# Weight staging of the feed-forward phase cut along shared/expert boundaries and spread over the token blocks, with the tail of the mixer's store moved to the sync queue

A Trainium2 kernel in raw Bass, reviewed for correctness before it was run.

## The reference

~~~python
import numpy as np
import jax
import jax.numpy as jnp
def _softmax(x, axis=-1):
    return jax.nn.softmax(x, axis=axis)
def _gelu(x):
    return jax.nn.gelu(x, approximate=True)
def _silu(x):
    return jax.nn.silu(x)
def _sigmoid(x):
    return jax.nn.sigmoid(x)
def _layernorm(x, axis=-1, eps=1e-05):
    m = jnp.mean(x, axis=axis, keepdims=True)
    v = jnp.var(x, axis=axis, keepdims=True)
    return (x - m) / jnp.sqrt(v + eps)
def _scatter_add(tgt, idx, src, axis=0):
    return tgt.at[idx].add(src)
def _segment_sum(src, seg, n):
    return jax.ops.segment_sum(src, seg, n)
kernel_name = 'mk_vit_tower_d1_tok_img768_r4_e8acd8'
def setup_inputs(seed: int=0):
    np.random.seed(seed)
    _w = jnp.asarray
    def _rec_inputs():
        import jax
        import jax.numpy as jnp
        _rk = jax.random.key(seed)
        x = -0.000356955 + 1 * jax.random.normal(jax.random.fold_in(_rk, 1), (64, 3, 224, 224), jnp.float32)
        return x
    x = _rec_inputs()
    def _L0_tok_setup():
        import jax, jax.numpy as jnp
        import numpy as np
        P = 16
        PW = P // 2 + 1
        EMBED = 192
        C_IN = 3
        NUM_PATCHES = 196
        key = jax.random.key(seed)
        ks = jax.random.split(key, 7)
        B, H, W = (128, 224, 224)
        in_feat = C_IN * P * PW
        return {'x': jax.random.normal(ks[0], (B, C_IN, H, W), dtype=jnp.float32), 'freq_weight_h': jnp.ones((P,), dtype=jnp.float32), 'freq_weight_w': jnp.ones((PW,), dtype=jnp.float32), 'proj_w': jax.random.normal(ks[1], (EMBED, in_feat), dtype=jnp.float32) / np.sqrt(in_feat), 'proj_b': jnp.zeros((EMBED,), dtype=jnp.float32), 'cls_token': jax.random.normal(ks[2], (1, 1, EMBED), dtype=jnp.float32), 'position_embeddings': jax.random.normal(ks[3], (1, NUM_PATCHES + 1, EMBED), dtype=jnp.float32)}
    _L0_tok_all = _L0_tok_setup()
    _L0_tok_in = {k: v for k, v in _L0_tok_all.items() if k in ('freq_weight_h', 'freq_weight_w', 'proj_w', 'proj_b', 'cls_token', 'position_embeddings')}
    del _L0_tok_all
    def _L0_attn_setup():
        import jax, jax.numpy as jnp
        import numpy as np
        BATCH, L, D, N = (8, 512, 192, 64)
        key = jax.random.key(seed)
        k_u, k_ar, k_ai, k_b, k_c, k_d = jax.random.split(key, 6)
        u = jax.random.normal(k_u, (BATCH, L, D), dtype=jnp.float32)
        A_re = -(0.5 + jax.random.uniform(k_ar, (D, N), dtype=jnp.float32))
        A_im = jax.random.normal(k_ai, (D, N), dtype=jnp.float32)
        B_mat = jax.random.normal(k_b, (D, N), dtype=jnp.float32)
        C_mat = jax.random.normal(k_c, (D, N), dtype=jnp.float32)
        delta = 0.001 + 0.1 * jax.random.uniform(k_d, (D,), dtype=jnp.float32)
        return {'u': u, 'A_re': A_re, 'A_im': A_im, 'B_mat': B_mat, 'C_mat': C_mat, 'delta': delta}
    _L0_attn_all = _L0_attn_setup()
    _L0_attn_in = {k: v for k, v in _L0_attn_all.items() if k in ('A_re', 'A_im', 'B_mat', 'C_mat', 'delta')}
    del _L0_attn_all
    def _L0_ffn_setup():
        import jax, jax.numpy as jnp
        import numpy as np
        B, S, D = (4, 256, 192)
        E = 8
        H = 192
        HS = 768
        TOPK_ROUTED = 2
        key = jax.random.key(seed)
        ks = jax.random.split(key, 10)
        w = lambda k, shape: jax.random.normal(k, shape, dtype=jnp.float32) * 0.02
        return {'x': jax.random.normal(ks[0], (B, S, D), dtype=jnp.float32), 'router_w': w(ks[1], (D, E)), 'w_gate': w(ks[2], (E, D, H)), 'w_up': w(ks[3], (E, D, H)), 'w_down': w(ks[4], (E, H, D)), 'ws_gate': w(ks[5], (D, HS)), 'ws_up': w(ks[6], (D, HS)), 'ws_down': w(ks[7], (HS, D)), 'sg_w': w(ks[8], (D, 1)), 'sg_b': jnp.zeros((1,), jnp.float32)}
    _L0_ffn_all = _L0_ffn_setup()
    _L0_ffn_in = {k: v for k, v in _L0_ffn_all.items() if k in ('router_w', 'w_gate', 'w_up', 'w_down', 'ws_gate', 'ws_up', 'ws_down', 'sg_w', 'sg_b')}
    del _L0_ffn_all
    return {'x': x, 'L0_tok_freq_weight_h': _L0_tok_in['freq_weight_h'], 'L0_tok_freq_weight_w': _L0_tok_in['freq_weight_w'], 'L0_tok_proj_w': _L0_tok_in['proj_w'], 'L0_tok_proj_b': _L0_tok_in['proj_b'], 'L0_tok_cls_token': _L0_tok_in['cls_token'], 'L0_tok_position_embeddings': _L0_tok_in['position_embeddings'], 'L0_attn_A_re': _L0_attn_in['A_re'], 'L0_attn_A_im': _L0_attn_in['A_im'], 'L0_attn_B_mat': _L0_attn_in['B_mat'], 'L0_attn_C_mat': _L0_attn_in['C_mat'], 'L0_attn_delta': _L0_attn_in['delta'], 'L0_ffn_router_w': _L0_ffn_in['router_w'], 'L0_ffn_w_gate': _L0_ffn_in['w_gate'], 'L0_ffn_w_up': _L0_ffn_in['w_up'], 'L0_ffn_w_down': _L0_ffn_in['w_down'], 'L0_ffn_ws_gate': _L0_ffn_in['ws_gate'], 'L0_ffn_ws_up': _L0_ffn_in['ws_up'], 'L0_ffn_ws_down': _L0_ffn_in['ws_down'], 'L0_ffn_sg_w': _L0_ffn_in['sg_w'], 'L0_ffn_sg_b': _L0_ffn_in['sg_b']}
def reference(x, L0_tok_freq_weight_h, L0_tok_freq_weight_w, L0_tok_proj_w, L0_tok_proj_b, L0_tok_cls_token, L0_tok_position_embeddings, L0_attn_A_re, L0_attn_A_im, L0_attn_B_mat, L0_attn_C_mat, L0_attn_delta, L0_ffn_router_w, L0_ffn_w_gate, L0_ffn_w_up, L0_ffn_w_down, L0_ffn_ws_gate, L0_ffn_ws_up, L0_ffn_ws_down, L0_ffn_sg_w, L0_ffn_sg_b):
    import jax
    import jax.numpy as jnp
    def _L0_tok_ref(x, freq_weight_h, freq_weight_w, proj_w, proj_b, cls_token, position_embeddings):
        import jax, jax.numpy as jnp
        import numpy as np
        P = 16
        PW = P // 2 + 1
        EMBED = 192
        C_IN = 3
        NUM_PATCHES = 196
        B, C, H, W = x.shape
        nH, nW = (H // P, W // P)
        N = nH * nW
        xp = x.reshape(B, C, nH, P, nW, P).transpose(0, 1, 2, 4, 3, 5).reshape(B, C, N, P, P)
        xf = jnp.fft.rfft2(xp, norm='ortho').real
        xf = xf * freq_weight_h[:, None] * freq_weight_w[None, :]
        xf = xf.transpose(0, 2, 1, 3, 4).reshape(B, N, C * P * PW)
        x_proj = xf @ proj_w.T + proj_b
        cls = jnp.broadcast_to(cls_token, (B, 1, EMBED))
        out = jnp.concatenate([cls, x_proj], axis=1) + position_embeddings
        return out
    def _L0_attn_ref(u, A_re, A_im, B_mat, C_mat, delta):
        import jax, jax.numpy as jnp
        import numpy as np
        BATCH, L, D, N = (8, 512, 192, 64)
        A = (A_re + 1j * A_im).astype(jnp.complex64)
        dA = delta[:, None].astype(jnp.complex64) * A
        A_bar = jnp.exp(dA)
        B_bar = (A_bar - 1.0) / A * B_mat.astype(jnp.complex64)
        seq_len = u.shape[1]
        ell = jnp.arange(seq_len, dtype=jnp.float32)
        vand = jnp.exp(dA[:, :, None] * ell[None, None, :])
        coef = C_mat.astype(jnp.complex64) * B_bar
        K = jnp.einsum('dn,dnl->dl', coef, vand)
        nfft = 2 * seq_len
        Kf = jnp.fft.fft(K, n=nfft, axis=-1)
        u_dl = jnp.transpose(u, (0, 2, 1)).astype(jnp.complex64)
        uf = jnp.fft.fft(u_dl, n=nfft, axis=-1)
        y = jnp.fft.ifft(uf * Kf[None, :, :], axis=-1)[..., :seq_len].real
        return jnp.transpose(y, (0, 2, 1))
    def _L0_ffn_ref(x, router_w, w_gate, w_up, w_down, ws_gate, ws_up, ws_down, sg_w, sg_b):
        import jax, jax.numpy as jnp
        import numpy as np
        B, S, D = (4, 256, 192)
        E = 8
        H = 192
        HS = 768
        TOPK_ROUTED = 2
        probs = jax.nn.softmax(x @ router_w, axis=-1)
        gates, idx = jax.lax.top_k(probs, TOPK_ROUTED)
        gates = gates / jnp.sum(gates, axis=-1, keepdims=True)
        n_exp = router_w.shape[1]
        dense_g = jnp.sum(jax.nn.one_hot(idx, n_exp, dtype=x.dtype) * gates[..., None], axis=-2)
        g = jax.nn.silu(jnp.einsum('bsd,edh->bseh', x, w_gate))
        u = jnp.einsum('bsd,edh->bseh', x, w_up)
        expert_out = jnp.einsum('bseh,ehd->bsed', g * u, w_down)
        routed = jnp.einsum('bse,bsed->bsd', dense_g, expert_out)
        shared = jax.nn.silu(x @ ws_gate) * (x @ ws_up) @ ws_down
        alpha = jax.nn.sigmoid(x @ sg_w + sg_b)
        return alpha * shared + (1.0 - alpha) * routed
    h = _L0_tok_ref(x, L0_tok_freq_weight_h, L0_tok_freq_weight_w, L0_tok_proj_w, L0_tok_proj_b, L0_tok_cls_token, L0_tok_position_embeddings)
    h = h + _L0_attn_ref(_layernorm(h, axis=-1), L0_attn_A_re, L0_attn_A_im, L0_attn_B_mat, L0_attn_C_mat, L0_attn_delta)
    h = h + _L0_ffn_ref(_layernorm(h, axis=-1), L0_ffn_router_w, L0_ffn_w_gate, L0_ffn_w_up, L0_ffn_w_down, L0_ffn_ws_gate, L0_ffn_ws_up, L0_ffn_ws_down, L0_ffn_sg_w, L0_ffn_sg_b)
    return h
_drawn_inputs = setup_inputs
def setup_inputs(seed=0):
    import zlib
    import numpy as np
    out = dict(_drawn_inputs(seed))
    spreads = {'L0_tok_freq_weight_h': (1.0, 0.2),
     'L0_tok_freq_weight_w': (1.0, 0.2),
     'L0_tok_proj_b': (0.0, 0.1)}
    factors = {'L0_ffn_router_w': 8.0,
     'L0_ffn_w_gate': 8.0,
     'L0_ffn_w_up': 8.0,
     'L0_ffn_w_down': 8.0,
     'L0_ffn_ws_gate': 8.0,
     'L0_ffn_ws_up': 8.0,
     'L0_ffn_ws_down': 8.0,
     'L0_ffn_sg_w': 8.0}
    for name, (base, spread) in spreads.items():
        noise = np.random.default_rng([zlib.crc32(name.encode()), seed]).standard_normal(out[name].shape)
        drawn = base * np.exp(spread * noise) if base else spread * noise
        out[name] = jnp.asarray(drawn.astype(out[name].dtype))
    for name, factor in factors.items():
        out[name] = (out[name] * factor).astype(out[name].dtype)
    return out
~~~

## The kernel before

This version passed the check below.

Parts that the change does not touch are left out, as marked.

~~~python
from contextlib import ExitStack
import numpy as np
import concourse.bass as bass
from concourse import mybir
F32 = mybir.dt.float32
F16 = mybir.dt.float16
U32 = mybir.dt.uint32
ALU = mybir.AluOpType
ACT = mybir.ActivationFunctionType
B, C, IMG, P = 64, 3, 224, 16
SIDE = IMG // P
NPATCH = SIDE * SIDE
HALF = NPATCH // 2
SEQ = NPATCH + 1
D = 192
DH = D // 2
KH, KW = P, P // 2 + 1
NFREQ = KH * KW
FCH = NFREQ // 2
NST = 64
E, HE, HS = 8, 192, 768
EPS = 1e-5
SCALE = 16.0
GI = 4
NG = B // GI
GT = GI * NPATCH
ROWS = 128
NX = 18
KA, KB = 15, 14
KL = KA * KB
CG = 8
NCG = D // CG
TC = NPATCH
DQ = DH // 2
SKIP = KL - SEQ
RW = SKIP + 1 + HALF + TC
AREA = max(3 * 2 * KA * DH, 4 * C * GT, NPATCH * DQ)
NTOK = B * SEQ
BT, NT = 512, 4
LAST_NT = 3
NBLK = NTOK // BT + 1
LAST_START = NTOK - LAST_NT * 128
FIRST_IMAGES = -(-2 * BT // SEQ)
NSH = HS // 128
XW = 2 * D
RX = XW + 8
W_SHARED = 4 * HS + NSH * D
W_EXPERT = 4 * HE + 2 * D
W_COLS = W_SHARED + E * W_EXPERT
UNIT = BT
CAP = NTOK + UNIT
FILL = E * CAP
NFILL = 3
XROWS = FILL + NFILL * UNIT
OUT_ROWS = NTOK + UNIT
NU = 60
MAX_UNITS = 2 * NTOK // UNIT + E
MIN_UNITS = -(-2 * NTOK // UNIT)
# ... lines 59 to 85 left out
def prepare(nc, io, u, w, area, scratch):
    taps, resid, mixed = scratch
    with ExitStack() as ctx:
        def sb(name, shape, dt=F32):
            return ctx.enter_context(nc.sbuf_tensor(name, shape, dt))
        def sem(name):
            return ctx.enter_context(nc.semaphore(name))
# ... lines 93 to 129 left out
        psw = ctx.enter_context(nc.psum_tensor("psw", [128, 2, 512], F32))
        psk = ctx.enter_context(nc.psum_tensor("psk", [128, 6, 512], F32))
# ... lines 132 to 141 left out
        def _(sp):
# ... lines 143 to 157 left out
            with nc.allow_non_contiguous_dma(reason="one tap of each channel"):
                for n in range(2):
                    for q in range(2):
                        rows = taps[n * DH:(n + 1) * DH, KL - 1, :].rearrange("(g q c) k -> q g c k", q=2, c=CG // 2)
                        dst = k0[:, n * DH + q * DQ:n * DH + (q + 1) * DQ, :]
                        sp.dma_start(dst.rearrange("p (g c) k -> p g c k", c=CG // 2),
                                     rows[q:q + 1]).then_inc(k0_in, 16)
            sp.wait_ge(hc_ready, 1)
            sp.dma_start(resid.rearrange("(b l) d -> l b d", l=SEQ)[0:1],
# ... lines 167 to 212 left out
        def _(dve):
# ... lines 214 to 265 left out
            tt(cf[:, 1], q[:, 2], v[:, 0], ALU.mult)
            def powers(t, first):
                nc.vector.memset(t[:, :, 0], 0.0)
                step(nc.vector.tensor_copy(t[:, :, 1], first))
# ... lines 270 to 287 left out
            nc.vector.scalar_tensor_tensor(out=zp[:, 1].rearrange("p d a -> p a d"), in0=sr[:, 1, ::-1], scalar=-1.0, in1=si[:, 0, ::-1],
                                           op0=ALU.mult, op1=ALU.subtract).then_inc(powers_ready, 1)
            dve.wait_ge(crs_ready, 1)
            step(nc.vector.tensor_scalar(uc[:], hc[:], cmv[:, 0:1], crs[:], ALU.subtract, ALU.mult))
            step(nc.vector.tensor_copy(ucs[:, :, 0], uc[:]))
            nc.vector.tensor_tensor(ucs[:, :, 1], uc[:], ucs[:, :, 0], ALU.subtract).then_inc(ucs_ready, 1)
            dve.wait_ge(wps_ready, 1)
            nc.vector.tensor_scalar(wf[:, 0:2], psw[:, 0, 0:2 * D].rearrange("p (c e) -> p c e", c=2), SCALE, None,
# ... lines 296 to 306 left out
            step(nc.vector.tensor_copy(ks[:, :, :, 0], kf))
            nc.vector.tensor_tensor(ks[:, :, :, 1], kf, ks[:, :, :, 0], ALU.subtract).then_inc(split_ready, 1)
            dve.wait_ge(k0_in, 64)
            tt(k0f[:], k0[:, :, 0], k0[:, :, 1], ALU.add)
            nc.vector.scalar_tensor_tensor(out=yc[:], in0=k0f[:], scalar=1.0 / SCALE, in1=uc[0:1, :],
                                           op0=ALU.mult, op1=ALU.mult).then_inc(yc_ready, 1)
def embed(nc, io, u, w, area, resid):
    with ExitStack() as ctx:
        def sb(name, shape, dt=F32):
            return ctx.enter_context(nc.sbuf_tensor(name, shape, dt))
        def sem(name):
            return ctx.enter_context(nc.semaphore(name))
# ... lines 319 to 339 left out
        ps = ctx.enter_context(nc.psum_tensor("ps", [HALF, 2 * GI, 512], F32))
# ... lines 341 to 345 left out
        PAIRS = NG // 2
        def low_u(engine, queue, done, n, g):
            queue.wait_ge(s["uh_ready"], g + 1)
            for k in range(2):
                last = engine.tensor_tensor(u[n][0:HALF, k, :, 1, bass.ds(GI * g, GI)],
                                            un[:, :, k, n * DH:(n + 1) * DH].rearrange("p b d -> p d b"),
                                            uh[:, :, k, n * DH:(n + 1) * DH].rearrange("p b d -> p d b"),
                                            ALU.subtract)
            last.then_inc(s[done], 1)
        @block.sync
        def _(sp):
            sp.dma_start(add[:], io["pos"][0]).then_inc(s["pos_in"], 16)
            sp.dma_start(pos[:], io["pos"][1]).then_inc(s["pos_in"], 16)
            def load(g, i, wait):
                if wait:
                    sp.wait_ge(s["xl_ready"], g - 1)
                    sp.wait_ge(s["es_ready"], g - 1)
                sp.dma_start(xa[i][:], io["xa"][bass.ds(g, 1)].rearrange("g p c t -> (g p) c t")).then_inc(s[f"x_in{i}"], 16)
                sp.dma_start(xb[i][:], io["xb"][bass.ds(g, 1)].rearrange("g p c t -> (g p) c t")).then_inc(s[f"x_in{i}"], 16)
                sp.dma_start(xe[i][:], io["xe"][bass.ds(g, 1)].rearrange("g p t -> (g p) t")).then_inc(s[f"x_in{i}"], 16)
            for i in range(2):
                load(i, i, False)
# ... lines 368 to 371 left out
        def _(act):
            def split(g, i):
                act.wait_ge(s[f"x_in{i}"], 24 * (g - i) + 48)
                nc.scalar.copy(eh[i][:], xe[i][:]).then_inc(s["eh_ready"], 1)
                for c in range(C):
                    act.wait_ge(s["folded"], C * g + c + 1)
                    nc.scalar.copy(xh[i][:, c], xa[i][:, c]).then_inc(s["xh_ready"], 1)
            def store(g, i):
                act.wait_ge(s["h_ready"], GI * (g + 1))
                rows = resid.rearrange("(b l) d -> b l d", l=SEQ)[bass.ds(GI * g, GI), 1:SEQ]
                for k in range(2):
                    act.dma_start(rows[:, k * HALF:(k + 1) * HALF].rearrange("b l d -> l b d"),
                                  h[i][:, :, k]).then_inc(s[f"h_out{i}"], 16)
            def normal(g, i):
                act.wait_ge(s["rs_ready"], g + 1)
                act.wait_ge(s["ul_d"], g + 1)
# ... lines 388 to 512 left out
                for i in range(2):
                    g = 2 * j + i
                    fold(g, i)
                    low_rows(g, i)
                    finish(g - 1, 1 - i, True)
                    low_u(nc.vector, dve, "ul_d", 0, g - 2)
            low_u(nc.vector, dve, "ul_d", 0, NG - 2)
            finish(NG - 1, 1, True)
            low_u(nc.vector, dve, "ul_d", 0, NG - 1)
def mix(nc, u, area, y_stored, taps, mixed):
    with ExitStack() as ctx:
        def sb(name, shape, dt=F32):
            return ctx.enter_context(nc.sbuf_tensor(name, shape, dt))
        def sem(name):
            return ctx.enter_context(nc.semaphore(name))
        CQ = CG // 2
        t = [sb(f"toeplitz{i}", [HALF + 1, 2, CQ, TC, 2], F16) for i in range(2)]
        ug = [sb(f"ug{i}", [HALF + 1, 2, 2, CQ, 2, B], F16) for i in range(2)]
        y = [sb("y", [128, NPATCH, DQ]), area[:, 0:NPATCH * DQ].rearrange("p (l d) -> p l d", l=NPATCH)]
        ps = ctx.enter_context(nc.psum_tensor("conv", [128, 4, 512], F32))
# ... lines 533 to 535 left out
        HG = NCG // 2
        t_in = (t_in0, t_in1)
        @block.sync
        def _(sp):
            def load(n, i, guarded):
                if guarded:
                    sp.wait_ge(conv1, n - 1)
# ... lines 543 to 575 left out
        def _(pe):
            def group(n, i, guarded):
# ... lines 578 to 581 left out
                for bank, (done, used) in enumerate(((conv0, y0), (conv1, y1))):
                    if guarded:
                        pe.wait_ge(used, n - 1)
                    for c in range(2 * bank, 2 * bank + 2):
# ... lines 586 to 591 left out
                        for a, (kk, uu) in enumerate(parts):
                            for q in range(2):
                                o = ps[q * B:(q + 1) * B, 2 * i + bank, col + HALF:col + TC]
                                last = nc.tensor.matmul(o, ug[i][0:HALF, 1, q, c, uu],
                                                        t[i][0:HALF, q, c, ::-1, kk][:, 0:HALF],
                                                        start=False, stop=(a == 2))
                    last.then_inc(done, 1)
            group(0, 0, False)
            group(1, 1, False)
            with pe.Fori(1, NCG // 2) as j:
                for i in range(2):
                    group(2 * j + i, i, True)
        def copy_out(eng, do, bank, done, ready, n, i, un):
            eng.wait_ge(ready, n + 1)
            at = (n - un * HG) * CQ + 2 * bank
            do(y[un][:, :, bass.ds(at, 2)].rearrange("p l c -> p c l"),
               ps[:, 2 * i + bank, 0:2 * TC].rearrange("p (c l) -> p c l", c=2)).then_inc(done, 1)
        @block.scalar
        def _(act):
            def scaled(o, a):
                return nc.scalar.mul(o, a, 1.0 / SCALE)
            def store(n, done, first, last):
                for q in range(2):
                    rows = mixed[2 * n + q].rearrange("(b l) d -> b (l d)", l=SEQ)[first:last, DQ:SEQ * DQ]
                    act.dma_start(rows, y[n][q * B + first:q * B + last].rearrange("p l d -> p (l d)")
                                  ).then_inc(done, 16)
            with act.Fori(0, HG // 2) as j:
                for i in range(2):
                    copy_out(act, scaled, 0, y0, conv0, 2 * j + i, i, 0)
            act.wait_ge(y0, HG)
            act.wait_ge(y1, HG)
            store(0, y_out, 0, B)
            with act.Fori(HG // 2, NCG // 2) as j:
                for i in range(2):
                    copy_out(act, scaled, 0, y0, conv0, 2 * j + i, i, 1)
            act.wait_ge(y_out, 32)
            act.wait_ge(y0, NCG)
            act.wait_ge(y1, NCG)
            store(1, y_stored[0], 0, FIRST_IMAGES)
            store(1, y_stored[1], FIRST_IMAGES, B)
        @block.vector
        def _(dve):
            def scaled(o, a):
                return nc.vector.tensor_scalar(o, a, 1.0 / SCALE, None, ALU.mult)
            group = gather(dve, nc.vector.tensor_copy, 0, u_ready)
            group(0, 0, 0)
            group(1, 1, 0)
            with dve.Fori(1, HG // 2) as j:
                for i in range(2):
                    copy_out(dve, scaled, 1, y1, conv1, 2 * j + i - 2, i, 0)
                    group(2 * j + i, i, 0)
            for i in range(2):
                copy_out(dve, scaled, 1, y1, conv1, HG - 2 + i, i, 0)
                group(HG + i, i, 1)
            with dve.Fori(HG // 2 + 1, NCG // 2) as j:
                for i in range(2):
                    copy_out(dve, scaled, 1, y1, conv1, 2 * j + i - 2, i, 1)
                    group(2 * j + i, i, 1)
            for i in range(2):
                copy_out(dve, scaled, 1, y1, conv1, NCG - 2 + i, i, 1)
def feed_forward(nc, io, y_stored, resid, mixed, routed, out):
    with ExitStack() as ctx:
        t = {"w": [ctx.enter_context(nc.sbuf_tensor(f"ffn_w_{n}", [128, W_COLS], F16)) for n in ("hi", "lo")],
             "ident": ctx.enter_context(nc.sbuf_tensor("ident", [128, 128], F16)),
             "units": ctx.enter_context(nc.sbuf_tensor("units", [128, 2, NU], U32)),
             "expert": ctx.enter_context(nc.sbuf_tensor("expert", [128, NU], F32)),
             "pairs": ctx.enter_context(nc.sbuf_tensor("pairs", [128, 1], U32))}
        shared_expert(nc, io, t, y_stored, resid, mixed, routed, out)
        routed_experts(nc, t, routed, out)
def shared_expert(nc, io, t, y_stored, resid, mixed, routed, out):
    with ExitStack() as ctx:
        def sb(name, shape, dt=F32):
            return ctx.enter_context(nc.sbuf_tensor(name, shape, dt))
        def sem(name):
            return ctx.enter_context(nc.semaphore(name))
        w, ident = t["w"], t["ident"]
        wa = [x[:, 0:2 * HS].rearrange("p (k h) -> p k h", k=2) for x in w]
        wb = [x[:, 2 * HS:4 * HS].rearrange("p (k h) -> p k h", k=2) for x in w]
        wd = [x[:, 4 * HS:W_SHARED].rearrange("p (m d) -> p m d", m=NSH) for x in w]
# ... lines 671 to 676 left out
        ctab = sb("ctab", [128, width])
        def const(name, shape="p n -> p n", **kw):
            at, n = fields[name]
            return ctab[:, at:at + n].rearrange(shape, **kw)
        valid, far = (const(n, "p (k t) -> p k t", k=2) for n in ("valid", "far"))
        iota = sb("iota", [128, NT, E])
        sgb = sb("sgb", [128, NT, E + 1])
        mhalf = sb("mhalf2", [128, NT, 1])
        eps = sb("eps2", [128, NT, 1])
        WST = 1120
        PIECES = W_COLS // WST
        stage = [sb(f"stage{i}", [128, WST]) for i in range(2)]
        hin = [sb(f"hin{i}", [128, NT, D]) for i in range(2)]
        yin = [sb(f"yin{i}", [128, NT, D]) for i in range(2)]
        h2 = [sb(f"h2_{i}", [128, NT, D]) for i in range(2)]
        ot = [sb(f"ot{i}", [128, NT, D]) for i in range(2)]
        st = sb("st2", [128, NT, 6])
        mv = sb("mv2", [128, NT, 2])
        ve = sb("ve2", [128, NT, 1])
        rs = sb("rs2", [128, NT, 1])
        xn = sb("xn", [128, NT, D])
# ... lines 698 to 734 left out
        sg = [sb(f"sg{i}", [128, BT]) for i in range(2)]
        hf = [sb(f"hf{i}", [128, BT]) for i in range(2)]
        hh = [sb(f"hh{i}", [128, BT], F16) for i in range(2)]
        hl = [sb(f"hl{i}", [128, BT], F16) for i in range(2)]
        psg = ctx.enter_context(nc.psum_tensor("psg", [128, 2, 512], F32))
        psu = ctx.enter_context(nc.psum_tensor("psu", [128, 2, 512], F32))
        psx = ctx.enter_context(nc.psum_tensor("psx", [128, 2, 512], F32))
        pso = ctx.enter_context(nc.psum_tensor("pso", [128, 2, 512], F32))
        px16 = [psx[:, i].bitcast(F16) for i in range(2)]
        names = ("const_in", "stage_in0", "stage_in1", "oh_ready", "rank_ps", "slots_ready",
                 "sent0", "sent1", "base_set", "table", "fill_ready", "base_ready", "fillers", "stage_hi", "stage_lo", "wrf_hi", "wr_ready", "memsets",
                 "rows_in0", "rows_in1", "h2_ready", "stats_ready", "mv_ready", "ve_ready", "rs_ready", "xn_ready",
                 "xhi_ready", "xlo_ready", "xt_ps", "xt_d", "xt_a", "lg_ps", "lg_ready", "route", "th_ready",
                 "g_ps", "u_ps", "sg_ready", "hf_ready",
                 "hh_ready", "hl_ready", "down", "kept", "out_ready", "stored0", "stored1")
        s = {name: sem("b_" + name) for name in names}
        block = ctx.enter_context(nc.Block())
        LOOPS = (NBLK - 3) // 2
        ROUTE = 14
        SENT = 32 * NT
        SHIFT = LAST_START
        def schedule(eng, body):
# ... lines 757 to 761 left out
            body(NBLK - 1, (NBLK - 1) % 2, LAST_NT, 0)
        def rows(dram, b, nt):
            at = b * BT if nt == NT else SHIFT
            return dram[bass.ds(at, nt * 128)].rearrange("(t p) d -> p t d", p=128)
# ... lines 766 to 768 left out
        def _(sp):
            consts = ((wrf, "w_r"), (ident, "ident"), (tri, "tri"), (iota, "iota"), (sgb, "sgb"), (ids, "ids"),
                      (ctab, "ctab"))
            for dst, src in consts:
                sp.dma_start(dst[:], io[src][:]).then_inc(s["const_in"], 16)
            def load(b, q, nt):
                sp.dma_start(hin[q][:, 0:nt], rows(resid, b, nt)).then_inc(s[f"rows_in{q}"], 16)
                for c in range(4):
                    sp.dma_start(yin[q][:, 0:nt, c * DQ:(c + 1) * DQ],
                                 rows(mixed[c], b, nt)).then_inc(s[f"rows_in{q}"], 16)
            for n in range(PIECES):
                if n >= 2:
                    sp.wait_ge(s["stage_lo"], n - 1)
                if n == 3:
                    sp.wait_ge(y_stored[0], 32)
                    load(0, 0, NT)
                    load(1, 1, NT)
                sp.dma_start(stage[n % 2][:], io["w_all"][:, n * WST:(n + 1) * WST]).then_inc(s[f"stage_in{n % 2}"], 16)
            def body(b, q, nt, nn):
                if not (isinstance(b, int) and b >= NBLK - 3) :
                    sp.wait_ge(s["h2_ready"], b + 1)
                    load(b + 2, q, NT)
            sp.wait_ge(y_stored[1], 32)
            body(0, 0, NT, NT)
            with sp.Fori(0, LOOPS - 1) as j:
                for i in range(2):
                    body(2 * j + 1 + i, 1 - i, NT, NT)
            body_last = ((NBLK - 4, NT), (NBLK - 3, LAST_NT))
            for b, nt in body_last:
                sp.wait_ge(s["h2_ready"], b + 1)
                load(b + 2, b % 2, nt)
            sp.wait_ge(s["fill_ready"], 1)
            for n in range(NFILL):
                sp.dma_start(routed[FILL + n * UNIT:FILL + (n + 1) * UNIT].rearrange("(t p) d -> p t d", p=128),
                             fill[:]).then_inc(s["fillers"], 16)
            sp.dma_start(out[NTOK:OUT_ROWS].rearrange("(t p) d -> p t d", p=128),
                         fill[:, :, 0:XW // 2].bitcast(F32)).then_inc(s["fillers"], 16)
            sp.wait_ge(s["base_ready"], 1)
            for e in range(E):
                at = nc.sync.value_load(base_u[0:1, e:e + 1], min_val=e * CAP, max_val=e * CAP + NTOK)
                sp.dma_start(routed[bass.ds(at, UNIT)].rearrange("(t p) d -> p t d", p=128),
# ... lines 810 to 814 left out
        def _(pe):
            def transposes(b, q, nt):
                pe.wait_ge(s["xlo_ready"], b + 1)
                if not is_first(b):
                    pe.wait_ge(s["slots_ready"], b)
                for c in range(3):
                    for t in range(nt):
# ... lines 822 to 835 left out
            def ranks(b, q, nt):
                pe.wait_ge(s["oh_ready"], b + 1)
                o = psx[:, 1, 384:384 + (NT + 1) * E]
                flat = oh[:].rearrange("p t e -> p (t e)")
# ... lines 840 to 842 left out
                last = nc.tensor.matmul(o, tri[:], flat, start=False, stop=True, skip_group_check=True)
                last.then_inc(s["rank_ps"], 1)
            def up(b, q, nt, nn, m):
                n = nt * 128
                if m >= 2 or not is_first(b):
                    pe.wait_ge(s["hf_ready"], chunk_sem(b, m) - 1)
                for k, (ps, done) in enumerate(((psg, "g_ps"), (psu, "u_ps"))):
                    cols = slice(m * 128, (m + 1) * 128)
                    prods = ((wa[0], 0), (wa[1], 0), (wa[0], 2), (wb[0], 1), (wb[1], 1))
                    for a, (wt, c) in enumerate(prods):
                        last = nc.tensor.matmul(ps[:, m % 2, 0:n], wt[:, k, cols], xt[q][:, c, 0:n],
                                                start=(a == 0), stop=(a == 4))
                    last.then_inc(s[done], 1)
            def down(b, nt, m):
                pe.wait_ge(s["hl_ready"], chunk_sem(b, m) + 1)
# ... lines 858 to 865 left out
                                                start=(a == 0 and m == 0 and t % 2 == 0),
                                                stop=(a == 2 and m == NSH - 1), skip_group_check=True)
                last.then_inc(s["down"], 1)
            pe.wait_ge(s["const_in"], 112)
            pe.wait_ge(s["wr_ready"], 1)
            pe.wait_ge(s["memsets"], 5)
            transposes(0, 0, NT)
            router(0, 0, NT)
            ranks(0, 0, NT)
            pe.wait_ge(s["stage_lo"], PIECES)
            def body(b, q, nt, nn):
                for m in range(NSH):
                    up(b, q, nt, nn, m)
                    if m >= 2:
                        down(b, nt, m - 2)
                    elif not is_first(b):
                        down(b - 1, NT, NSH - 2 + m)
                    if nn and m == 2:
                        transposes(b + 1, 1 - q, nn)
# ... lines 885 to 892 left out
        def _(act):
            act.wait_ge(s["const_in"], 112)
            nc.scalar.mul(wrf[:], wrf[:], SCALE).then_inc(s["wrf_hi"], 1)
            act.wait_ge(s["wrf_hi"], 1)
            nc.scalar.copy(wr[0][:], wrf[:]).then_inc(s["wrf_hi"], 1)
            def x_high(b, q, nt):
                act.wait_ge(s["xn_ready"], b + 1)
                if not is_first(b):
# ... lines 901 to 910 left out
            def silu(b, nt, m):
# ... lines 912 to 915 left out
                nc.scalar.activation(sg[m % 2][:, 0:n], psg[:, m % 2, 0:n], ACT.Silu,
                                     scale=1.0 / SCALE).then_inc(s["sg_ready"], 1)
            def high(b, nt, m, first=False):
                n = nt * 128
                act.wait_ge(s["hf_ready"], chunk_sem(b, m) + 1)
# ... lines 921 to 923 left out
            def keep(b, q, nt):
                act.wait_ge(s["h2_ready"], b + 1)
                act.wait_ge(s[f"stored{q}"], 8 * (b - q) + 16)
                nc.scalar.copy(ot[q][:, 0:nt], h2[q][:, 0:nt]).then_inc(s["kept"], 1)
            def store(b, q, nt):
                act.wait_ge(s["out_ready"], b + 1)
                if nt == LAST_NT:
                    for i in range(2):
                        act.wait_ge(s[f"stored{i}"], 8 * b + 16)
                act.dma_start(rows(out, b, nt), ot[q][:, 0:nt]).then_inc(s[f"stored{q}"], 16)
            for n in range(PIECES):
                if n == 7:
                    x_high(0, 0, NT)
                act.wait_ge(s[f"stage_in{n % 2}"], 16 * (n // 2 + 1))
                nc.scalar.mul(w[0][:, n * WST:(n + 1) * WST], stage[n % 2][:], SCALE).then_inc(s["stage_hi"], 1)
            x_out(0, 0, NT)
            tanh(0, NT)
            def body(b, q, nt, nn):
                for m in range(NSH):
                    silu(b, nt, m)
                    if m >= 1:
                        high(b, nt, m - 1, first=is_first(b) and m - 1 < 2)
                    elif not is_first(b):
                        high(b - 1, NT, NSH - 1)
                    if m == 2 and not is_first(b):
                        store(b - 1, 1 - q, NT)
                    if m == 4:
                        keep(b, q, nt)
                    if nn and m == 1:
                        x_high(b + 1, 1 - q, nn)
                    if nn and m == 3:
                        x_out(b + 1, 1 - q, nn)
                    if nn and m == 4:
                        tanh(b + 1, nn)
            schedule(act, body)
            high(NBLK - 1, LAST_NT, NSH - 1)
            store(NBLK - 1, (NBLK - 1) % 2, LAST_NT)
            act.wait_ge(s[f"stored{(NBLK - 1) % 2}"], 8 * (NBLK + 1) + 16)
        @block.gpsimd
        def _(pool):
# ... lines 964 to 974 left out
            def x_low(b, q, nt):
                pool.wait_ge(s["xhi_ready"], b + 1)
                nc.gpsimd.tensor_tensor(xs[q][:, 0:nt, D:D + 64], xn[:, 0:nt, 128:D], xs[q][:, 0:nt, 128:D], ALU.subtract)
                nc.gpsimd.tensor_tensor(xs[q][:, 0:nt, D + 64:XW], xn[:, 0:nt, 0:128], xs[q][:, 0:nt, 0:128],
                                        ALU.subtract).then_inc(s["xlo_ready"], 1)
            def low(b, nt, m, first=False):
                n = nt * 128
                pool.wait_ge(s["hh_ready"], chunk_sem(b, m) + 1)
                nc.gpsimd.tensor_tensor(hl[m % 2][:, 0:n], hf[m % 2][:, 0:n], hh[m % 2][:, 0:n],
                                        ALU.subtract).then_inc(s["hl_ready"], 1)
            def send(b, q, t):
                if t == 0:
                    pool.wait_ge(s["slots_ready"], b + 1)
                    nc.gpsimd.tensor_tensor(carry[:], eps[:, 0], eps[:, 0], ALU.add)
                for k in range(2):
# ... lines 990 to 1008 left out
            low(NBLK - 1, LAST_NT, NSH - 1)
            pool.wait_ge(s["sent1"], SENT // 2 * (NBLK - 1))
            pool.wait_ge(s["sent0"], SENT // 2 * (NBLK - 1) + 32 * LAST_NT)
        @block.vector
        def _(dve):
            dve.wait_ge(s["memsets"], 5)
            dve.wait_ge(s["const_in"], 112)
            dve.wait_ge(s["wrf_hi"], 2)
            nc.vector.tensor_tensor(wr[1][:], wrf[:], wr[0][:], ALU.subtract).then_inc(s["wr_ready"], 1)
            def add(b, q, nt):
                dve.wait_ge(s[f"rows_in{q}"], 40 * (b - q) + 80)
# ... lines 1020 to 1032 left out
                last.then_inc(s["mv_ready"], 1)
            def normal(b, q, nt):
                dve.wait_ge(s["rs_ready"], b + 1)
                for t in range(nt):
# ... lines 1037 to 1048 left out
            def logits(b, q, nt):
# ... lines 1050 to 1057 left out
                nc.vector.tensor_tensor(z[:, 0:nt, 0:1], m8[:, 0:nt, 0:1], m8[:, 0:nt, 1:2],
                                        ALU.subtract).then_inc(s["route"], 1)
                for t in range(nt):
                    last = nc.vector.max_index(ix[:, t], m8[:, t], lg[:, t, 0:E])
# ... lines 1062 to 1069 left out
                mask = valid[:, int(nt == LAST_NT)].unsqueeze(2).to_broadcast([128, NT, E])
                nc.vector.tensor_tensor(oh[:, 0:NT], both[:], mask, ALU.mult).then_inc(s["oh_ready"], 1)
            def slots(b, q, nt):
                dve.wait_ge(s["th_ready"], b + 1)
# ... lines 1074 to 1084 left out
                nc.vector.tensor_copy(words[q][:, 0:nt, 0:1],
                                      ids[:, bass.ds(at, nt)].unsqueeze(2))
                dve.wait_ge(s["rank_ps"], b + 1)
                step(nc.vector.tensor_tensor(rank[:, 0:nt],
                                             psx[:, 1, 384:384 + nt * E].rearrange("p (t e) -> p t e", e=E),
# ... lines 1090 to 1102 left out
                step(nc.vector.tensor_copy(slot[q][:, :, 0:nt], slotf[:, :, 0:nt]), b, 14)
                nc.vector.tensor_copy(ixf[:, 0:nt], ixf[:, 0:nt]).then_inc(s["slots_ready"], 1)
            def unit_table():
                k = [0]
# ... lines 1107 to 1110 left out
                X = mybir.AxisListType.X
# ... lines 1112 to 1155 left out
                        out=ot[q][:, t], in0=pso[:, t // 2, (t % 2) * D:(t % 2 + 1) * D],
                        scalar=alpha[q][:, t:t + 1], in1=ot[q][:, t], op0=ALU.mult, op1=ALU.add)
                last.then_inc(s["out_ready"], 1)
            for i in range(2):
                dve.sem_inc(s[f"stored{i}"], 16)
            nc.vector.tensor_copy(base[:], const("cap")).then_inc(s["base_set"], 1)
            dve.wait_ge(s["base_set"], 1)
            nc.vector.tensor_copy(fill[:, :, XW // 2:XW // 2 + 1],
                                  ids[:, NBLK * NT:(NBLK + 1) * NT].unsqueeze(2)).then_inc(s["fill_ready"], 1)
            for n in range(PIECES):
                if n == 5:
                    add(0, 0, NT)
                    normal(0, 0, NT)
                dve.wait_ge(s["stage_hi"], n + 1)
                hi, lo = (x[:, n * WST:(n + 1) * WST] for x in w)
                nc.vector.scalar_tensor_tensor(out=lo, in0=stage[n % 2][:], scalar=SCALE, in1=hi, op0=ALU.mult,
                                               op1=ALU.subtract).then_inc(s["stage_lo"], 1)
            x_out(0, 0, NT)
            logits(0, 0, NT)
            slots(0, 0, NT)
            def body(b, q, nt, nn):
                for m in range(NSH):
                    hidden(b, nt, m)
                    if nn and m == 0:
                        add(b + 1, 1 - q, nn)
                        normal(b + 1, 1 - q, nn)
                    if m == 1 and not is_first(b):
                        token_out(b - 1, 1 - q, NT)
                    if nn and m == 2:
                        x_out(b + 1, 1 - q, nn)
                    if nn and m == 3:
                        logits(b + 1, 1 - q, nn)
                    if nn and m == 4:
                        slots(b + 1, 1 - q, nn)
            schedule(dve, body)
            token_out(NBLK - 1, (NBLK - 1) % 2, LAST_NT)
            unit_table()
def routed_experts(nc, t, routed, out):
    with ExitStack() as ctx:
        def sb(name, shape, dt=F32):
            return ctx.enter_context(nc.sbuf_tensor("unit_" + name, shape, dt))
# ... lines 1197 to 1215 left out
        psg = ctx.enter_context(nc.psum_tensor("u_gate", [128, 512], F32))
        psu = ctx.enter_context(nc.psum_tensor("u_up", [128, 512], F32))
        psc = ctx.enter_context(nc.psum_tensor("u_short", [128, 512], F32))
        psx = ctx.enter_context(nc.psum_tensor("u_turn", [128, 2, 512], F32))
        pso = ctx.enter_context(nc.psum_tensor("u_out", [128, 2, 512], F32))
# ... lines 1221 to 1224 left out
        s = {name: ctx.enter_context(nc.semaphore("r_" + name)) for name in names}
# ... lines 1226 to 1242 left out
        def _(sp):
            n = pairs(nc.sync)
            def load(i, q):
                wait(sp, "xt_ps", 2 * (i - 1))
                wait(sp, "meta", i - 1)
# ... lines 1248 to 1253 left out
        def _(pe):
# ... lines 1255 to 1266 left out
            def up(i, q):
# ... lines 1268 to 1273 left out
                for k, (ps, done) in enumerate(((psg, "g_ps"), (psu, "u_ps"), (psc, "c_ps"))):
                    a, b = k * 128, 2 * HE + k * 128
                    prods = ((0, a, 0), (1, a, 0), (0, a, 2), (0, b, 1), (1, b, 1))
                    for m, (part, off, c) in enumerate(prods):
                        last = nc.tensor.matmul(ps[:], w[part][:, bass.ds(col + off, 128)], xt[q][:, c],
                                                start=(m == 0), stop=(m == 4))
                    last.then_inc(s[done], 1)
            def down(i, q):
                col = table(nc.tensor, 1, i)
# ... lines 1283 to 1305 left out
        def _(act):
            n = pairs(nc.scalar)
            S = slice(128 - H1, 128)
# ... lines 1309 to 1319 left out
            def body(i, q):
                act.wait_ge(s["g_ps"], i + 1)
                wait(act, "h0_ready", i)
                nc.scalar.activation(sg0[:], psg[:], ACT.Silu, scale=1.0 / SCALE).then_inc(s["sg0_ready"], 1)
                act.wait_ge(s["c_ps"], i + 1)
                wait(act, "h1_ready", i)
                nc.scalar.activation(sg1[S], psc[0:H1], ACT.Silu, scale=1.0 / SCALE).then_inc(s["sg1_ready"], 1)
                act.wait_ge(s["h0_ready"], i + 1)
                wait(act, "down", i - 1)
# ... lines 1329 to 1337 left out
        def _(pool):
# ... lines 1339 to 1354 left out
            def body(i, q):
                pool.wait_ge(s["h0h_ready"], i + 1)
                nc.gpsimd.tensor_tensor(h0l[q][:], h0[q][:], h0h[q][:], ALU.subtract).then_inc(s["h0l_ready"], 1)
                if not (isinstance(i, int) and i == 0):
                    add(i - 1, 1 - q)
# ... lines 1360 to 1365 left out
        def _(dve):
            n = pairs(nc.vector)
            S = slice(128 - H1, 128)
# ... lines 1369 to 1395 left out
            def body(i, q):
# ... lines 1397 to 1405 left out
                dve.wait_ge(s["h1h_ready"], i + 1)
                nc.vector.tensor_tensor(h1s[q][0:H1], h1[q][S], h1s[q][S], ALU.subtract).then_inc(s["h1l_ready"], 1)
                x_out(i + 1, 1 - q)
                if not (isinstance(i, int) and i == 0):
                    y_out(i - 1, 1 - q)
            schedule(n, dve, body)
            y_out(2 * n - 1, 1)
def build(nc, io, out):
    taps = nc.dram_tensor("taps", (D, RW, 2), F16, kind="Internal").ap()
    resid = nc.dram_tensor("resid", (NTOK, D), F32, kind="Internal").ap()
    mixed = nc.dram_tensor("mixed", (4, NTOK, DQ), F32, kind="Internal").ap()
    routed = nc.dram_tensor("routed", (XROWS, RX // 2), U32, kind="Internal").ap()
    with ExitStack() as outer:
        y_stored = [outer.enter_context(nc.semaphore(f"y_stored{i}")) for i in range(2)]
        area = outer.enter_context(nc.sbuf_tensor("area", [128, AREA], F32))
        with ExitStack() as ctx:
            u = [ctx.enter_context(nc.sbuf_tensor(f"u{i}", [HALF + 1, 2, DH, 2, B], F16)) for i in range(2)]
            with ExitStack() as emb:
                w = {"hi": emb.enter_context(nc.sbuf_tensor("w_hi", [ROWS, C, D], F16)),
                     "lo": emb.enter_context(nc.sbuf_tensor("w_lo", [ROWS, C, D], F16)),
                     "x": emb.enter_context(nc.sbuf_tensor("w_x", [NX, D], F16)),
                     "signs": emb.enter_context(nc.sbuf_tensor("signs", [NX, 2], F32))}
                load_signs(nc, io, w)
                prepare(nc, io, u, w, area, (taps, resid, mixed))
                embed(nc, io, u, w, area, resid)
            mix(nc, u, area, y_stored, taps, mixed)
        feed_forward(nc, io, y_stored, resid, mixed, routed, out)
def load_signs(nc, io, w):
    with nc.semaphore("signs_in") as signs_in, nc.Block() as block:
        @block.sync
        def _(sp):
            sp.dma_start(w["signs"][:], io["signs"][:]).then_inc(signs_in, 16)
            sp.wait_ge(signs_in, 16)
def constants():
    fa, fx = dft_constants()
    signs = np.zeros((NX, 2), np.float32)
# ... lines 1442 to 1471 left out
def layout(inputs):
# ... lines 1473 to 1479 left out
    a["xe"] = np.tile(rest, (1, 3, 1))
    a["pw"] = g["tok_proj_w"].T.reshape(C, 2, FCH, D).transpose(2, 1, 0, 3)
    wh = np.repeat(g["tok_freq_weight_h"], KW).reshape(2, FCH)
    ww = np.tile(g["tok_freq_weight_w"], KH).reshape(2, FCH)
# ... lines 1484 to 1510 left out
def kernel(**inputs):
# ... lines 1512 to 1516 left out
    for name, a in layout(inputs).items():
        arrays[f"in_{name}_dram"] = a
        io[name] = nc.dram_tensor(f"in_{name}_dram", a.shape, _mybir.dt.from_np(a.dtype), kind="ExternalInput").ap()
    out = nc.dram_tensor("out_0_dram", (OUT_ROWS, D), _mybir.dt.float32, kind="ExternalOutput").ap()
# ... lines 1521 to 1524 left out
~~~

## The change

The feed-forward phase should start its first token block once the shared-expert weights are converted, instead of waiting for all weights. The weights are therefore cut into four shared pieces and eight expert pieces. The expert pieces are loaded and split into high and low halves between the chunks of block 0 and of the last two blocks. The store of images 6 to 63 of the second mixer half is issued later, from the sync engine, so that the first row loads and shared weights go ahead of it.

~~~diff
--- before.py
+++ after.py
@@ -518,8 +518,12 @@
                     low_u(nc.vector, dve, "ul_d", 0, g - 2)
             low_u(nc.vector, dve, "ul_d", 0, NG - 2)
             finish(NG - 1, 1, True)
             low_u(nc.vector, dve, "ul_d", 0, NG - 1)
+def store_mixed(queue, y, mixed, n, done, first, last):
+    for q in range(2):
+        rows = mixed[2 * n + q].rearrange("(b l) d -> b (l d)", l=SEQ)[first:last, DQ:SEQ * DQ]
+        queue.dma_start(rows, y[q * B + first:q * B + last].rearrange("p l d -> p (l d)")).then_inc(done, 16)
 def mix(nc, u, area, y_stored, taps, mixed):
     with ExitStack() as ctx:
         def sb(name, shape, dt=F32):
             return ctx.enter_context(nc.sbuf_tensor(name, shape, dt))
@@ -610,12 +614,9 @@
         def _(act):
             def scaled(o, a):
                 return nc.scalar.mul(o, a, 1.0 / SCALE)
             def store(n, done, first, last):
-                for q in range(2):
-                    rows = mixed[2 * n + q].rearrange("(b l) d -> b (l d)", l=SEQ)[first:last, DQ:SEQ * DQ]
-                    act.dma_start(rows, y[n][q * B + first:q * B + last].rearrange("p l d -> p (l d)")
-                                  ).then_inc(done, 16)
+                store_mixed(act, y[n], mixed, n, done, first, last)
             with act.Fori(0, HG // 2) as j:
                 for i in range(2):
                     copy_out(act, scaled, 0, y0, conv0, 2 * j + i, i, 0)
             act.wait_ge(y0, HG)
@@ -626,10 +627,9 @@
                     copy_out(act, scaled, 0, y0, conv0, 2 * j + i, i, 1)
             act.wait_ge(y_out, 32)
             act.wait_ge(y0, NCG)
             act.wait_ge(y1, NCG)
-            store(1, y_stored[0], 0, FIRST_IMAGES)
-            store(1, y_stored[1], FIRST_IMAGES, B)
+            store(1, y_stored, 0, FIRST_IMAGES)
         @block.vector
         def _(dve):
             def scaled(o, a):
                 return nc.vector.tensor_scalar(o, a, 1.0 / SCALE, None, ALU.mult)
@@ -648,18 +648,18 @@
                     copy_out(dve, scaled, 1, y1, conv1, 2 * j + i - 2, i, 1)
                     group(2 * j + i, i, 1)
             for i in range(2):
                 copy_out(dve, scaled, 1, y1, conv1, NCG - 2 + i, i, 1)
-def feed_forward(nc, io, y_stored, resid, mixed, routed, out):
+def feed_forward(nc, io, area, y_stored, resid, mixed, routed, out):
     with ExitStack() as ctx:
         t = {"w": [ctx.enter_context(nc.sbuf_tensor(f"ffn_w_{n}", [128, W_COLS], F16)) for n in ("hi", "lo")],
              "ident": ctx.enter_context(nc.sbuf_tensor("ident", [128, 128], F16)),
              "units": ctx.enter_context(nc.sbuf_tensor("units", [128, 2, NU], U32)),
              "expert": ctx.enter_context(nc.sbuf_tensor("expert", [128, NU], F32)),
              "pairs": ctx.enter_context(nc.sbuf_tensor("pairs", [128, 1], U32))}
-        shared_expert(nc, io, t, y_stored, resid, mixed, routed, out)
+        shared_expert(nc, io, t, area, y_stored, resid, mixed, routed, out)
         routed_experts(nc, t, routed, out)
-def shared_expert(nc, io, t, y_stored, resid, mixed, routed, out):
+def shared_expert(nc, io, t, area, y_stored, resid, mixed, routed, out):
     with ExitStack() as ctx:
         def sb(name, shape, dt=F32):
             return ctx.enter_context(nc.sbuf_tensor(name, shape, dt))
         def sem(name):
@@ -682,11 +682,15 @@
         iota = sb("iota", [128, NT, E])
         sgb = sb("sgb", [128, NT, E + 1])
         mhalf = sb("mhalf2", [128, NT, 1])
         eps = sb("eps2", [128, NT, 1])
-        WST = 1120
-        PIECES = W_COLS // WST
-        stage = [sb(f"stage{i}", [128, WST]) for i in range(2)]
+        cuts = [n * W_SHARED // 4 for n in range(4)] + [W_SHARED + e * W_EXPERT for e in range(E + 1)]
+        pieces = [(lo, hi - lo) for lo, hi in zip(cuts, cuts[1:])]
+        stage = [sb(f"stage{i}", [128, W_EXPERT]) for i in range(2)]
+        LATER = {0: (4, 5, 6), NBLK - 2: (7, 8, 9), NBLK - 1: (10, 11)}
+        def staged_at(b, m):
+            late = LATER.get(b, ()) if isinstance(b, int) else ()
+            return late[m // 2:m // 2 + 1] if m % 2 else ()
         hin = [sb(f"hin{i}", [128, NT, D]) for i in range(2)]
         yin = [sb(f"yin{i}", [128, NT, D]) for i in range(2)]
         h2 = [sb(f"h2_{i}", [128, NT, D]) for i in range(2)]
         ot = [sb(f"ot{i}", [128, NT, D]) for i in range(2)]
@@ -740,9 +744,9 @@
         psu = ctx.enter_context(nc.psum_tensor("psu", [128, 2, 512], F32))
         psx = ctx.enter_context(nc.psum_tensor("psx", [128, 2, 512], F32))
         pso = ctx.enter_context(nc.psum_tensor("pso", [128, 2, 512], F32))
         px16 = [psx[:, i].bitcast(F16) for i in range(2)]
-        names = ("const_in", "stage_in0", "stage_in1", "oh_ready", "rank_ps", "slots_ready",
+        names = ("const_in", "mixed_out", "stage_in0", "stage_in1", "oh_ready", "rank_ps", "slots_ready",
                  "sent0", "sent1", "base_set", "table", "fill_ready", "base_ready", "fillers", "stage_hi", "stage_lo", "wrf_hi", "wr_ready", "memsets",
                  "rows_in0", "rows_in1", "h2_ready", "stats_ready", "mv_ready", "ve_ready", "rs_ready", "xn_ready",
                  "xhi_ready", "xlo_ready", "xt_ps", "xt_d", "xt_a", "lg_ps", "lg_ready", "route", "th_ready",
                  "g_ps", "u_ps", "sg_ready", "hf_ready",
@@ -775,29 +779,41 @@
                 sp.dma_start(hin[q][:, 0:nt], rows(resid, b, nt)).then_inc(s[f"rows_in{q}"], 16)
                 for c in range(4):
                     sp.dma_start(yin[q][:, 0:nt, c * DQ:(c + 1) * DQ],
                                  rows(mixed[c], b, nt)).then_inc(s[f"rows_in{q}"], 16)
-            for n in range(PIECES):
+            def stage_in(n):
                 if n >= 2:
                     sp.wait_ge(s["stage_lo"], n - 1)
-                if n == 3:
-                    sp.wait_ge(y_stored[0], 32)
-                    load(0, 0, NT)
-                    load(1, 1, NT)
-                sp.dma_start(stage[n % 2][:], io["w_all"][:, n * WST:(n + 1) * WST]).then_inc(s[f"stage_in{n % 2}"], 16)
+                at, width = pieces[n]
+                sp.dma_start(stage[n % 2][:, 0:width], io["w_all"][:, at:at + width]).then_inc(s[f"stage_in{n % 2}"], 16)
+            stage_in(0)
+            stage_in(1)
+            sp.wait_ge(y_stored, 32)
+            load(0, 0, NT)
+            load(1, 1, NT)
+            stage_in(2)
+            stage_in(3)
+            y = area[:, 0:NPATCH * DQ].rearrange("p (l d) -> p l d", l=NPATCH)
+            store_mixed(sp, y, mixed, 1, s["mixed_out"], FIRST_IMAGES, B)
+            stage_in(4)
+            stage_in(5)
             def body(b, q, nt, nn):
                 if not (isinstance(b, int) and b >= NBLK - 3) :
                     sp.wait_ge(s["h2_ready"], b + 1)
                     load(b + 2, q, NT)
-            sp.wait_ge(y_stored[1], 32)
+            sp.wait_ge(s["mixed_out"], 32)
             body(0, 0, NT, NT)
+            for n in (6, 7, 8):
+                stage_in(n)
             with sp.Fori(0, LOOPS - 1) as j:
                 for i in range(2):
                     body(2 * j + 1 + i, 1 - i, NT, NT)
             body_last = ((NBLK - 4, NT), (NBLK - 3, LAST_NT))
             for b, nt in body_last:
                 sp.wait_ge(s["h2_ready"], b + 1)
                 load(b + 2, b % 2, nt)
+            for n in (9, 10, 11):
+                stage_in(n)
             sp.wait_ge(s["fill_ready"], 1)
             for n in range(NFILL):
                 sp.dma_start(routed[FILL + n * UNIT:FILL + (n + 1) * UNIT].rearrange("(t p) d -> p t d", p=128),
                              fill[:]).then_inc(s["fillers"], 16)
@@ -871,9 +887,9 @@
             pe.wait_ge(s["memsets"], 5)
             transposes(0, 0, NT)
             router(0, 0, NT)
             ranks(0, 0, NT)
-            pe.wait_ge(s["stage_lo"], PIECES)
+            pe.wait_ge(s["stage_lo"], 4)
             def body(b, q, nt, nn):
                 for m in range(NSH):
                     up(b, q, nt, nn, m)
                     if m >= 2:
@@ -930,13 +946,15 @@
                 if nt == LAST_NT:
                     for i in range(2):
                         act.wait_ge(s[f"stored{i}"], 8 * b + 16)
                 act.dma_start(rows(out, b, nt), ot[q][:, 0:nt]).then_inc(s[f"stored{q}"], 16)
-            for n in range(PIECES):
-                if n == 7:
-                    x_high(0, 0, NT)
+            def stage_high(n):
+                at, width = pieces[n]
                 act.wait_ge(s[f"stage_in{n % 2}"], 16 * (n // 2 + 1))
-                nc.scalar.mul(w[0][:, n * WST:(n + 1) * WST], stage[n % 2][:], SCALE).then_inc(s["stage_hi"], 1)
+                nc.scalar.mul(w[0][:, at:at + width], stage[n % 2][:, 0:width], SCALE).then_inc(s["stage_hi"], 1)
+            for n in range(4):
+                stage_high(n)
+            x_high(0, 0, NT)
             x_out(0, 0, NT)
             tanh(0, NT)
             def body(b, q, nt, nn):
                 for m in range(NSH):
@@ -950,8 +968,10 @@
                     if m == 4:
                         keep(b, q, nt)
                     if nn and m == 1:
                         x_high(b + 1, 1 - q, nn)
+                    for n in staged_at(b, m):
+                        stage_high(n)
                     if nn and m == 3:
                         x_out(b + 1, 1 - q, nn)
                     if nn and m == 4:
                         tanh(b + 1, nn)
@@ -1161,16 +1181,18 @@
             nc.vector.tensor_copy(base[:], const("cap")).then_inc(s["base_set"], 1)
             dve.wait_ge(s["base_set"], 1)
             nc.vector.tensor_copy(fill[:, :, XW // 2:XW // 2 + 1],
                                   ids[:, NBLK * NT:(NBLK + 1) * NT].unsqueeze(2)).then_inc(s["fill_ready"], 1)
-            for n in range(PIECES):
-                if n == 5:
-                    add(0, 0, NT)
-                    normal(0, 0, NT)
+            def stage_low(n):
+                at, width = pieces[n]
                 dve.wait_ge(s["stage_hi"], n + 1)
-                hi, lo = (x[:, n * WST:(n + 1) * WST] for x in w)
-                nc.vector.scalar_tensor_tensor(out=lo, in0=stage[n % 2][:], scalar=SCALE, in1=hi, op0=ALU.mult,
-                                               op1=ALU.subtract).then_inc(s["stage_lo"], 1)
+                hi, lo = (x[:, at:at + width] for x in w)
+                nc.vector.scalar_tensor_tensor(out=lo, in0=stage[n % 2][:, 0:width], scalar=SCALE, in1=hi,
+                                               op0=ALU.mult, op1=ALU.subtract).then_inc(s["stage_lo"], 1)
+            for n in range(4):
+                stage_low(n)
+            add(0, 0, NT)
+            normal(0, 0, NT)
             x_out(0, 0, NT)
             logits(0, 0, NT)
             slots(0, 0, NT)
             def body(b, q, nt, nn):
@@ -1180,8 +1202,10 @@
                         add(b + 1, 1 - q, nn)
                         normal(b + 1, 1 - q, nn)
                     if m == 1 and not is_first(b):
                         token_out(b - 1, 1 - q, NT)
+                    for n in staged_at(b, m):
+                        stage_low(n)
                     if nn and m == 2:
                         x_out(b + 1, 1 - q, nn)
                     if nn and m == 3:
                         logits(b + 1, 1 - q, nn)
@@ -1415,9 +1439,9 @@
     resid = nc.dram_tensor("resid", (NTOK, D), F32, kind="Internal").ap()
     mixed = nc.dram_tensor("mixed", (4, NTOK, DQ), F32, kind="Internal").ap()
     routed = nc.dram_tensor("routed", (XROWS, RX // 2), U32, kind="Internal").ap()
     with ExitStack() as outer:
-        y_stored = [outer.enter_context(nc.semaphore(f"y_stored{i}")) for i in range(2)]
+        y_stored = outer.enter_context(nc.semaphore("y_stored"))
         area = outer.enter_context(nc.sbuf_tensor("area", [128, AREA], F32))
         with ExitStack() as ctx:
             u = [ctx.enter_context(nc.sbuf_tensor(f"u{i}", [HALF + 1, 2, DH, 2, B], F16)) for i in range(2)]
             with ExitStack() as emb:
@@ -1428,9 +1452,9 @@
                 load_signs(nc, io, w)
                 prepare(nc, io, u, w, area, (taps, resid, mixed))
                 embed(nc, io, u, w, area, resid)
             mix(nc, u, area, y_stored, taps, mixed)
-        feed_forward(nc, io, y_stored, resid, mixed, routed, out)
+        feed_forward(nc, io, area, y_stored, resid, mixed, routed, out)
 def load_signs(nc, io, w):
     with nc.semaphore("signs_in") as signs_in, nc.Block() as block:
         @block.sync
         def _(sp):
~~~

## The check

The check is the build for the chip, then a run in the instruction-level simulator with its race detector on. The run must end, and the outputs must be finite and agree with the reference within bounds. The ways it can end:

A. it passes
B. a data race: two accesses to the same memory (SBUF, PSUM or DRAM) that nothing orders, a PSUM bank conflict among them
C. a semaphore race: a wait that different increments can meet, or an increment or clear that is not ordered with a wait and can change what the wait sees
D. deadlock or hang: instructions wait on each other for ever, whether the build finds the cycle, the simulator stops, or the run times out
E. NaN or inf turns up in an output or on the way
F. wrong values: finite, but they differ from the reference by more than the check allows
G. a read of memory that was never written or still holds another tile's data, or an access out of bounds
H. the build refuses the kernel: no space, an operand or instruction that the hardware rules do not allow, or a check of the builder such as low-precision accumulation
I. the chip stops the program with an error

## The review, before the run

The numbers used below are NTOK = 12608, NBLK = 25, LOOPS = 11, FIRST_IMAGES = 6, W_SHARED = 4224, W_EXPERT = 1152 and W_COLS = 13440.

**Piece table.** `cuts` is 0, 1056, 2112, 3168, 4224, 5376, … 13440, which gives 12 pieces. Four are 1056 wide and eight are 1152 wide, and `stage` is 1152 wide. The first four end exactly at W_SHARED, so `wa`, `wb` and `wd` are complete when PE passes `pe.wait_ge(s["stage_lo"], 4)`. Later pieces write columns from 4224 up, which PE does not read in this block.

**Staging order, the place of least trust.** All three engines must walk pieces 0 to 11 in one order.
- ACT and DVE do 0–3 up front. `staged_at` then gives block 0: 4, 5, 6 at m = 1, 3, 5; block 23: 7, 8, 9; block 24: 10, 11 at m = 1, 3. Blocks 1–22 run in a loop with a non-int `b` and stage nothing.
- The five omitted lines of `schedule` must pass block 23 as an int. SP's loop over 1–20 plus 21 and 22, and LOOPS = 11, fit that.
- SP's `stage_in(n)` waits for `stage_lo >= n - 1`. Piece 6 needs 5 (block 0, m = 1), 7 needs 6 (m = 3) and 8 needs 7 (m = 5).
- Piece 9 needs 8 (block 23, m = 1), 10 needs 9 (m = 3) and 11 needs 10 (m = 5). Each producer precedes the consumer's turn.
- ACT waits for `16 * (n // 2 + 1)`. Piece 8 waits for 80 on `stage_in0` (pieces 0, 2, 4, 6, 8), and piece 11 for 96 on `stage_in1`. A buffer never has two loads in flight.

**Deadlock.**
- SP stalls before its loop until DVE ends block 0. By then `load(2, 0, NT)` is issued, and block 3's rows are needed only in block 2.
- In block 0, DVE needs only rows 0 and 1, which are loaded before piece 2.
- `stage_low` at m = 1 makes DVE wait for ACT's `x_high(b + 1)`, whose input `normal(b + 1)` ran on DVE at m = 0. DVE's `x_out` at m = 2 already depended on that path through PE.
- At m = 3, ACT needs `silu(3)` and `high(2)`. Those rest on `hidden(1)` and `hidden(2)`, both issued earlier on DVE.
- The fillers move behind piece 11. Every wait on that path before the one for `base_ready` is met by block 23.

**Stage reuse and visibility.** The overwrite of `stage[n % 2]` is ordered by `stage_lo`, which itself follows `stage_hi`. Nobody waits for `stage_lo` = 12 now. DVE then runs `hidden(24, 4)`, `hidden(24, 5)` and `token_out`. ACT waits for their `hf_ready` and `out_ready` before the block ends. In-order completion on DVE therefore puts the last low halves ahead of `routed_experts`.

**Mixer output.**
- `y[1]` lives in `area`, which is allocated in `outer` and written by nothing in the feed-forward.
- ACT waits for `y0` and `y1` at NCG before leaving `mix`, so both writers' data is complete at the block boundary before SP reads `area`.
- `y_stored` receives exactly 2 × 16 and is awaited at 32. `mixed_out` likewise receives two increments of 16 and is awaited at 32.
- `load(0)` and `load(1)` read rows 0–1023, while the first store covers six images, 1182 rows. The late store writes rows from 1182 up, so it is disjoint from those loads.
- `load(2)` reads rows 1024–1535 and comes after `sp.wait_ge(s["mixed_out"], 32)`.

**Space.** `stage` grows by 256 bytes per partition. The visible feed-forward buffers, with estimates for the omitted ones, come to about 162 KB with `area`. The mixer phase already reaches about 194 KB and built. One semaphore is removed and one added.

**Numerics and shapes.** The high/low split is elementwise and unchanged, and the slices of `stage`, `w` and `w_all` agree in width. PSUM use is untouched.

**Residual doubt.** An omitted line could still name `PIECES` or `WST`, or `schedule` could differ from what its surroundings imply. Nothing shown points to either.

Chances: A 89%, B 3%, C 1%, D 3%, E 0.5%, F 1%, G 1%, H 1%, I 0.5%.

Forecast: A.

## The result

The version passed the check.

## Why

The version passed, and the printed lines show what carries most of the risky places.

**Cut and consumer.** `cuts` gives 0, 1056, 2112, 3168, 4224, then steps of 1152 up to 13440, so there are 12 pieces. The fourth ends at W_SHARED = 4224, where `wd` ends. `pe.wait_ge(s["stage_lo"], 4)` therefore covers every column of `wa`, `wb` and `wd`. A wait for 3 would not by itself have covered `wd` columns 3168 to 4223, which `down` reads. They would then have rested on DVE's order, since `transposes(0, 0, NT)` already waits on `xlo_ready`, which comes after DVE's `normal(0, 0, NT)` and so after its `stage_low(3)`. Later pieces start at 4224, and no printed matmul of this block reads there.

**One order on three engines.**
- ACT and DVE both take 0–3 in front, then 4, 5, 6 in block 0, then 7, 8, 9 in block 23 and 10, 11 in block 24, through the same `staged_at`.
- SP's `sp.wait_ge(s["stage_lo"], n - 1)` admits piece n only after piece n − 2, the last user of that buffer, has been converted.
- Pieces 6, 7 and 8 need counts 5, 6 and 7, which block 0 reaches at m = 1, 3 and 5. Pieces 7 and 8 then stay in the stage buffers until block 23.
- Pieces 9, 10 and 11 need 8, 9 and 10, which block 23 reaches at the same m.
- ACT's waits of `16 * (n // 2 + 1)` are exact, since one load at most is in flight per buffer.

**The condition in the omitted lines.** `staged_at` stages nothing for a non-int `b`. Had `schedule` passed block 23 as a register, `stage_lo` would have stayed at 7. SP stands at `stage_in(9)`, waiting for 8. ACT, later in its own stream, stands at `stage_high(10)`, waiting for 96 on `stage_in0` with 80 reached. That is a hang. The pass shows that block 23 arrives as an int.

**SP's place in the rows.** SP stops at pieces 6 to 8 until DVE is at the end of block 0. `load(2, 0, NT)` is issued before that stop. Block 3's rows are first used in block 2. A stop placed before `body(0, 0, NT, NT)` would have delayed block 2's rows, though DVE does not need them until block 1.

**The late store.**
- `y` is a view of `area`, which `build` allocates in `outer`, and no printed line of the feed-forward writes it. Storing `y[0]` this way would have read a tensor that `mix` has released.
- ACT's waits for `y0` and `y1` at NCG stand before the end of its part of `mix`.
- The early store covers rows 0 to 1181 except the first row of each image, which `DQ:SEQ * DQ` leaves out. The first two loads read rows 0 to 1023 after `sp.wait_ge(y_stored, 32)`.
- Block 2 reads rows 1024 to 1535, after `sp.wait_ge(s["mixed_out"], 32)`. Without that wait, the load would race with the store of images 6 and 7.

**Numerics.** Scaling and the high/low split are elementwise, so the new cuts change no value.

**Not settled.** No printed wait asks for `stage_lo` = 11 or 12. What puts pieces 10 and 11 ahead of `routed_experts` is either DVE's order up to the increments ACT waits for, or the end of the block. Both versions reuse released SBUF from phase to phase, which points to a meeting of the engines there, but its code is not printed. The slips above are not run. Whether the new order saves time is not shown.

## On a chip

No chip run is shown. The Trainium skill's page "DMA: Bandwidth & Descriptors" says that only the full increment means all data landed, and the new waits (`y_stored` and `mixed_out` at 32 after two DMAs each) ask for that. By the same page's rule for k, the 58-image store would run on 2 of the 16 DMA engines, so how well it hides behind block 0 is open.

## The review in hindsight

The forecast was right. The deciding step was the walk of pieces 0 to 11 over SP, ACT and DVE with actual counts ("Piece 6 needs 5 (block 0, m = 1), 7 needs 6 (m = 3) and 8 needs 7 (m = 5)"), together with the row ranges 1182 and 1024–1535 for the split store. It also named the right weak place: `schedule` must pass block 23 as an int.

One step was looser than it reads. It should have been marked as resting on that or on the end of the block. The space figure of 162 KB leans on estimates for omitted buffers, while the 194 KB of the mixer phase can be summed from its printed allocations; for the change itself, the solid part is that `stage` grew by 256 bytes per partition while the rest of the printed allocations stayed the same.

## What to carry to other kernels

When a staging loop is spread over a schedule, list for each engine the order in which it takes the pieces, and check every wait count against the step that reaches it, including the trips where the index is a register and the staging is skipped. When a consumer's wait is lowered from all pieces to the first few, check that the cut falls on the end of what it reads, and find what now orders the last pieces before their later reader. When a store moves into a later phase, check that its source outlives the phase it came from, and that each early load lies inside the part already stored.
